# A change to a kernel

A Trainium2 kernel in raw Bass. Each change is traced through the code before it is run; then its result is given, and at the end why.

## The inputs

The reference program's inputs, by name, type and shape:

~~~text
L0_attn_x: float32 [16, 512, 128]
L0_attn_norm1_w: float32 [128]
L0_attn_in_proj_w: float32 [548, 128]
L0_attn_conv_w: float32 [288, 4]
L0_attn_conv_b: float32 [288]
L0_attn_A_log: float32 [4, 16]
L0_attn_dt_bias: float32 [4]
L0_attn_D: float32 [4]
L0_attn_out_proj_w: float32 [128, 256]
L0_attn_norm2_w: float32 [128]
L0_attn_gate_w: float32 [352, 128]
L0_attn_up_w: float32 [352, 128]
L0_attn_down_w: float32 [128, 352]
L0_ffn_weight_q: int8 [128, 128]
L0_ffn_weight_scale: float32 [128]
L0_ffn_bias: float32 [128]
~~~

## The kernel

This version passes the check below. Parts that the changes do not touch are left out, as marked.

~~~python
from contextlib import ExitStack
import numpy as np
import concourse.bass as bass
from concourse import mybir
ALU = mybir.AluOpType
ACT = mybir.ActivationFunctionType
AX = mybir.AxisListType
F32 = mybir.dt.float32
BF16 = mybir.dt.bfloat16
I8 = mybir.dt.int8
I32 = mybir.dt.int32
P = 128
NB, SEQ = 16, 512
BP = 2
PAIRS = NB // BP
T = BP * SEQ
NT = T // P
CB = SEQ // P
# ... lines 19 to 23 left out
SUB = 32
NSUB = P // SUB
TAPS = 4
BCW = T // 4
LANES_IN = 16 * 2 * BP
ROUND = 1.5 * 2.0 ** 23
TWO_PI = 6.283185
BIG = 1e35
SEM_DMA = 16
# ... lines 33 to 37 left out
MID, OWN, NR = 4, 20, 24
def reused(engine, sem, n):
    if not (isinstance(n, int) and n == 0):
        engine.wait_ge(sem, n)
def build(nc, x, w_in, w_rep, w_gu, w_out, w_down, w_q, cols, rows, out):
    x_t = x.rearrange("b (c p) d -> (b c) p d", p=P)
    out_t = out.rearrange("b (c p) d -> (b c) p d", p=P)
    with ExitStack() as ctx:
# ... lines 46 to 49 left out
        def sems(names):
            return [ctx.enter_context(nc.semaphore(n)) for n in names.split()]
# ... lines 52 to 65 left out
        quarter = sb("quarter", [P, 1])
        nquarter = sb("nquarter", [P, 1])
        mhalf = sb("mhalf", [P, NT])
        eps = sb("eps", [P, 2, NT])
        turn = sb("turn", [P, 1])
        part = sb("part", [P, 3, NT])
        xa = sb("xa", [P, NT, P])
        xf = sb("xf", [P, NT, P])
        xnx = sb("xnx", [P, 4, NT, P + 1])
        xr = sb("xr", [P, NT, P])
# ... lines 76 to 78 left out
        bst = sb("bst", [P, NT, 6])
        mv = sb("mv", [P, NT, 3])
        xscl = sb("xscl", [P, 3, NT])
        st = sb("st", [P, 8, NT])
# ... lines 83 to 88 left out
        bc = sb("bc", [P, BCW])
        bcs = sb("bcs", [P, BCW])
# ... lines 91 to 98 left out
        rk = sb("rk", [P, SEQ + 1])
        trig = sb("trig", [P, 3, SEQ + 1])
# ... lines 101 to 103 left out
        kk = sb("kk", [P, 2, SEQ])
        qq = sb("qq", [P, 2, SEQ])
        rx = sb("rx", [P, CB, NR])
        rt = sb("rt", [P, NT, NR])
        kc = sb("kc", [P, NT, P])
# ... lines 109 to 111 left out
        ke = sb("ke", [P, NT, P])
# ... lines 113 to 121 left out
        W0 = ps("W0", [P, T])
        W1 = ps("W1", [P, T])
        W2 = ps("W2", [P, T])
        X = ps("X", [P, SEQ])
# ... lines 126 to 141 stand in the diff
         own_exp, rx_ready, rt_in, rho_ready, k_dt, k_b, k_parts, q_c, q_parts, kc_in, qf_in,
         ncos_ready, qd_ready, qa_ready, qc_ready, q0_ready, ke_ready) = sems(
            "sp_min sp_exp sp_ln dt_ready x2 lg_ready sr_steps atan_in atan turns "
            "th_ready th_round frac sin_ready fabs cos_ready big_ready own_diff block_diff "
            "own_exp rx_ready rt_in rho_ready k_dt k_b k_parts q_c q_parts kc_in qf_in "
            "ncos_ready qd_ready qa_ready qc_ready q0_ready ke_ready")
        (keT_mm, keT_ready, g_mm, gs_ready, within_mm, ku_mm, state, o_mm, skip_added, yg_ready, out_mm, h_ready,
         h_sq, h_rstd, hn_ready, hnT_mm, hnT_ready, gu_mm, gsilu, ff_ready, down_mm, rest_mm,
         gq_mm, g_scaled, g_wscaled, g_bias, g_ready, s_ready, sg_done, part_ready, res_ready) = sems(
# ... lines 151 to 156 left out
        FIRST = SEM_DMA * len(first_loads)
        LATER = SEM_DMA * len(later_loads)
        POOL_SET_FIRST = 13
# ... lines 160 to 163 left out
        def xn_of(m):
            return xnx[:, m % 4, :, 0:P]
# ... lines 166 to 173 left out
        def has_cur(k):
            return not isinstance(k, int) or k >= 0
        def has_next(k):
            return not isinstance(k, int) or k + 1 < PAIRS
        def has_norm(k):
            return not isinstance(k, int) or k + 2 < PAIRS
        def has_load(k):
            return not isinstance(k, int) or k + 3 < PAIRS
        def chunks(a):
            return a.rearrange("p (c t) -> p c t", t=P) if len(a.shape) == 2 else a.rearrange("p b (c t) -> p (b c) t", t=P)
        @block.sync
# ... lines 185 to 191 stand in the diff
                sp_.dma_start(to, frm).then_inc(later_in, SEM_DMA)
# ... lines 193 to 199 stand in the diff
                        sp_.dma_start(to[phase::2, CB * b:CB * b + CB], part(frm[HL * b:HL * b + HL], phase)).then_inc(sem, SEM_DMA)
            def stage(k, par):
                n = k + 1
                if has_next(k):
                    sp_.wait_ge(rx_ready, n + 1)
# ... lines 205 to 214 stand in the diff
                if not isinstance(k, int) or k > 0:
                    for b in range(BP):
                        sp_.wait_ge(res_ready, 2 * k - 1 + b)
                        sp_.dma_start(tokens(out_t, k - 1, CB * b, CB), xf[:, CB * b:CB * b + CB]).then_inc(out_done, SEM_DMA)
                    sp_.wait_ge(out_done, SEM_DMA * BP * k)
                sp_.dma_start(xf[:], tokens(x_t, k)).then_inc(xf_in, SEM_DMA)
                if not has_next(k):
                    for i, (first, n_) in enumerate(((0, CB), (CB, CB // 2), (CB + CB // 2, CB // 2))):
                        sp_.wait_ge(res_ready, 2 * k + 1 + i)
                        sp_.dma_start(tokens(out_t, k, first, n_), xf[:, first:first + n_]).then_inc(out_done, SEM_DMA)
# ... lines 225 to 227 left out
        def _(pool):
            TT = nc.gpsimd.tensor_tensor
# ... lines 230 to 241 left out
            def join_halves(m):
                pool.wait_ge(stats, NT * (m + 1))
                reused(pool, xn_ready, NT * m)
                even, odd = bst[:, :, 0:3], bst[:, :, 3:6]
                TT(mv[:, :, 0], even[:, :, 1], odd[:, :, 1], ALU.add).then_inc(halves, 1)
                TT(mv[:, :, 1], even[:, :, 1], odd[:, :, 1], ALU.subtract).then_inc(halves, 1)
                TT(mv[:, :, 2], even[:, :, 2], odd[:, :, 2], ALU.add).then_inc(halves, 1)
                pool.wait_ge(halves, 3 * m)
                TT(mv[:, :, 0:3:2], mv[:, :, 0:3:2], part[:, 0:2, :].rearrange("p i c -> p c i"), ALU.mult).then_inc(joined, 1)
                TT(mv[:, :, 1], mv[:, :, 1], mv[:, :, 1], ALU.mult).then_inc(joined, 1)
                pool.wait_ge(joined, 4 * m - 2)
                TT(mv[:, :, 1], mv[:, :, 1], part[:, 2, :], ALU.mult).then_inc(joined, 1)
                pool.wait_ge(joined, 4 * m - 1)
# ... lines 255 to 269 stand in the diff
                TT(st[:, 2, :], st[:, 1, :], st[:, 1, :], ALU.mult).then_inc(r1_t, 1)
                pool.wait_ge(r1_t, 3 * m + 1)
                TT(st[:, 3, :], st[:, 2, :], mv[:, :, 1], ALU.mult).then_inc(r1_t, 1)
                pool.wait_ge(r1_t, 3 * m + 2)
                TT(st[:, 3, :], st[:, 3, :], eps[:, 1, :], ALU.add).then_inc(r1_t, 1)
                pool.wait_ge(r1_t, 3 * m + 3)
                TT(st[:, 4, :], st[:, 3, :], mhalf[:], ALU.pow).then_inc(r1, 1)
# ... lines 277 to 280 left out
            def scale_and_bias(k):
                gk = g_of(k)
                pool.wait_ge(g_scaled, NT * (k + 1))
                TT(gk[:], gk[:], row[:, R_WS, :].unsqueeze(1).broadcast_to([P, NT, P]), ALU.mult).then_inc(g_wscaled, 1)
                pool.wait_ge(g_wscaled, k + 1)
                TT(gk[:], gk[:], row[:, R_BIAS, :].unsqueeze(1).broadcast_to([P, NT, P]), ALU.add).then_inc(g_bias, 1)
            def gate_sums(k):
                pool.wait_ge(g_ready, k + 1)
                for b in range(BP):
                    cc = slice(CB * b, CB * b + CB)
# ... lines 291 to 297 stand in the diff
                    TT(xf[:, cc], g[:, cc], xf[:, cc], ALU.add).then_inc(res_ready, 1)
            def last_stage(k):
                for b in range(BP):
# ... lines 301 to 307 stand in the diff
                        pool.wait_ge(hn_ready, 2 * k + 2)
                    pool.wait_ge(res_ready, 2 * k)
                    TT(g[:, cc], xa[:, cc], xn_of(k)[:, cc], ALU.mult).then_inc(sg_done, 1)
# ... lines 311 to 322 stand in the diff
                    sub = "p c (k t) -> p c k t"
                    mids = big[:, :, SUB // 2::SUB]
                    own = mids.unsqueeze(3).broadcast_to([P, CB, NSUB, SUB])
                    TT(ekq[:, 0].rearrange(sub, t=SUB), big[:, :, 0:P].rearrange(sub, t=SUB), own, ALU.subtract).then_inc(own_diff, 1)
                    TT(ekq[:, 1].rearrange(sub, t=SUB), own, big[:, :, 1:].rearrange(sub, t=SUB), ALU.subtract).then_inc(own_diff, 1)
                    reused(pool, rt_in, LANES_IN * n)
                    starts, ends = big[:, :, 0:P:SUB], big[:, :, SUB::SUB]
                    mid_to_end = rx[:, :, MID:OWN].rearrange("p c (i j) -> p c i j", j=NSUB)
                    TT(mid_to_end, mids.unsqueeze(3).broadcast_to([P, CB, NSUB, NSUB]),
                       ends.unsqueeze(2).broadcast_to([P, CB, NSUB, NSUB]), ALU.subtract).then_inc(block_diff, 1)
                    TT(rx[:, :, 0:MID], big[:, :, 0:1].broadcast_to([P, CB, NSUB]), ends, ALU.subtract).then_inc(block_diff, 1)
# ... lines 334 to 340 stand in the diff
                    results(k - 1)
                    last_stage(k)
                    return
                if has_cur(k):
# ... lines 345 to 347 left out
                    for b in range(BP):
                        factors_of_h(k, b)
                    if k > 0:
                        pool.wait_ge(hn_ready, 2 * k + 2)
                        results(k - 1)
# ... lines 353 to 362 stand in the diff
                    TT(q0b, qf[:].rearrange(blocks, t=SUB), rt[:, :, OWN:].unsqueeze(3).broadcast_to([P, NT, NSUB, SUB]), ALU.mult).then_inc(qa_ready, 1)
                    pool.wait_ge(qa_ready, n + 1)
                    reused(pool, g_mm, 2 * NH * n)
                    for i in range(NSUB - 1):
# ... lines 367 to 372 stand in the diff
                    if not has_cur(k):
                        norm_factors(2)
                if has_cur(k):
                    scale_and_bias(k)
                    if has_load(k):
                        norm_factors(k + 3)
# ... lines 379 to 382 left out
        def _(pe):
# ... lines 384 to 390 left out
            def spread_bc(W, sel, which):
                for j in range(4):
                    b, half = divmod(j, 2)
                    i_ = mm(W[HL * b:HL * b + HL, SEQ * half + BCW * which:SEQ * half + BCW * which + BCW],
# ... lines 395 to 402 stand in the diff
                        i_ = transpose(W[b][:, P * j:P * j + P], xr[:, CB * b + j, :], ident)
                    i_.then_inc(xrT_mm, 1)
            def front_bc(m, par):
                pe.wait_ge(xrT_ready, 2 * m + 2)
                for j in range(4):
                    b, t0 = divmod(BCW * j, SEQ)
                    i_ = mm(Y[32 * j:32 * j + 32, 0:BCW + TAPS - 1], win[:, 2 * DI:2 * DI + 2 * NS],
                            xrT[:, par, b, t0:t0 + BCW + TAPS - 1], start=True, stop=True)
                i_.then_inc(bc_mm, 1)
# ... lines 412 to 425 left out
            def scores(k, b, c_):
                W = (W1, W2)[c_]
                last = [None, None]
                for j in range(CB):
                    for i in range(NSUB):
                        s0 = SUB * i
                        for e in range(2):
                            r = slice(32 * (2 * c_ + e), 32 * (2 * c_ + e) + 32)
                            last[e] = mm(W[s0:s0 + SUB, SEQ * e + P * j + s0:SEQ * e + P * j + P],
                                         kc[r, CB * b + j, s0:s0 + SUB], qc[r, CB * b + j, i, s0:], start=True, stop=True)
                last[0].then_inc(g_mm, 1)
                last[1].then_inc(g_mm, 1)
# ... lines 438 to 468 left out
            def output_projection(k, par, b):
                W = (Y, W0)[b]
# ... lines 471 to 538 left out
            def last_stage(k, par):
# ... lines 540 to 590 left out
                for i in range(2):
                    for j in range(CB // 2 * i, CB // 2 * i + CB // 2):
                        for f in range(3):
                            w = FT[f]
                            i_ = mm((Y[:], W1[:])[i][:, P * j:P * j + P], ff[0:w, f, SEQ + P * j:SEQ + P * j + P], wd[0:w, f, :],
                                    start=(f == 0), stop=(f == 2))
                    i_.then_inc(down_mm, 1)
            def keep_busy(W, n):
                for _ in range(n):
# ... lines 600 to 607 stand in the diff
            def decays_to_compact(n, W):
                pe.wait_ge(bcn_ready, n + 1)
                spread_bc(W, row[:, R_SEL, 0:HL], 0)
                spread_bc(W, selc, 1)
            def sum_squares(n):
                pe.wait_ge(bc_sq, n + 1)
                mm(Y[:, 0:BCW], row[:, R_ONES, :], bcs[:], start=True, stop=True).then_inc(ss_mm, 1)
            def quantised_to_features(n):
                pe.wait_ge(xq_ready, n + 1)
                pe.wait_ge(ss_ln, 4 * n + 1)
# ... lines 618 to 620 left out
            def parts_in_place(n):
                pe.wait_ge(kc_in, LANES_IN * (n + 1))
                pe.wait_ge(qd_ready, n + 1)
# ... lines 624 to 641 stand in the diff
                front_dt(1, 1)
                pe.wait_ge(sz_ready, 1)
                for b in range(BP):
                    z_last(0, 0, b, W0[:, SEQ * b:SEQ * b + SEQ])
# ... lines 646 to 657 stand in the diff
                if not has_cur(k):
                    first_stage()
                    return
# ... lines 661 to 663 left out
                pe.wait_ge(uT_ready, 2 * k + 2)
                scores(k, 0, 1)
                pe.wait_ge(xrT_ready, 2 * n + 2)
# ... lines 667 to 751 left out
                if has_norm(k):
                    pe.wait_ge(bc_conv, 3 * (k + 2) + 3)
# ... lines 754 to 756 left out
                parts_in_place(n)
                pe.wait_ge(uT_ready, 2 * n + 1)
                scores(n, 0, 0)
                pe.wait_ge(ff_ready, 3 * k + 3)
                down_rest(k)
            stages(stage)
# ... lines 763 to 776 stand in the diff
                A(keT[:], chunks(Y[:, 0:P * (CB - 1)]), ACT.Copy).then_inc(keT_ready, 1)
            def evacuate_u(n, half, W):
                act.wait_ge(uT_mm, 2 * n + half + 1)
                A(uT[:, CB * half:CB * half + CB, :], W[:].rearrange("p (c d) -> p c d", d=DI), ACT.Copy).then_inc(uT_ready, 1)
            def squares(k, b):
                act.wait_ge(h_ready, 2 * k + b + 1)
                for j in range(CB * b, CB * b + CB):
                    A(hnx[:, j, :], xnx[:, k % 4, j, :], ACT.Square, accum_out=hst[:, 0, j:j + 1]).then_inc(h_sq, 1)
# ... lines 785 to 787 left out
            def scale_quantised(k, b):
# ... lines 789 to 791 left out
                W = X if b == 0 and not has_next(k) else Y
                for j in range(CB):
                    A(g_of(k)[:, CB * b + j, :], W[:, P * j:P * j + P], ACT.Copy,
                      scale=xscl[:, k % 3, CB * b + j:CB * b + j + 1]).then_inc(g_scaled, 1)
# ... lines 796 to 801 left out
            def chunk_decays(n):
                act.wait_ge(rt_in, LANES_IN * (n + 1))
                reused(act, state, 2 * n)
                over = rt[:, :, NSUB - 1].rearrange("p (b j) -> p b j", j=CB)[:, :, 1:CB - 1]
                A(rho[:, :, :, 1:], over.unsqueeze(2).broadcast_to([P, BP, DH, CB - 2]), ACT.Copy).then_inc(rho_ready, 1)
            def place_own_queries(n):
                act.wait_ge(qf_in, LANES_IN * (n + 1))
                reused(act, g_mm, 2 * NH * n)
                A(q_own, qf[:].rearrange("p c (k t) -> p c k t", t=SUB), ACT.Copy).then_inc(qd_ready, 1)
            def last_tap(n, c_, par):
                act.wait_ge(u_mm, 2 * n + c_ + 1)
                A(u[:, par, c_, :], (W2 if n == 0 and c_ else W1)[:], ACT.Identity, bias=c(C_CB + c_),
                  scale=c(C_CW + TAPS * c_ + TAPS - 1)).then_inc(u_tap, 1)
# ... lines 815 to 818 left out
            def front_tap(m):
                act.wait_ge(bc_mm, m + 1)
                reused(act, bcn_ready, m)
                A(bc[:], Y[:, TAPS - 1:TAPS - 1 + BCW], ACT.Identity, bias=c(C_BCB), scale=c(C_BCW + TAPS - 1)).then_inc(bc_tap, 1)
            def silu_bc(m):
                act.wait_ge(bc_conv, 3 * m + 3)
                A(bc[:], bc[:], ACT.Silu).then_inc(bc_silu, 1)
                act.wait_ge(bc_silu, m + 1)
                A(bcs[:], bc[:], ACT.Square).then_inc(bc_sq, 1)
            def softplus(m):
                act.wait_ge(sp_min, m + 1)
# ... lines 830 to 840 stand in the diff
                A(sr[:], sr[:], ACT.Ln, bias=1.0).then_inc(sr_steps, 1)
                act.wait_ge(sr_steps, 3 * n + 2)
                A(sr[:], sr[:], ACT.Exp, scale=-1.0).then_inc(sr_steps, 1)
            def norms_of_bc(n):
                for i, (fn, arg) in enumerate(((ACT.Ln, {"bias": floor[:]}), (ACT.Exp, {"scale": 0.5}), (ACT.Ln, {"bias": tiny[:]}),
                                               (ACT.Exp, {"scale": -1.0}))):
                    if i == 0:
                        act.wait_ge(ss_mm, n + 1)
                    else:
                        act.wait_ge(ss_ln, 4 * n + i)
                    A(bcs[:], Y[:, 0:BCW] if i == 0 else bcs[:], fn, **arg).then_inc(ss_ln, 1)
            def evacuate_quantised(n, par):
                act.wait_ge(xqT_mm, n + 1)
                A(xqT[:, par, :], Yb, ACT.Copy).then_inc(xqT_ready, 1)
            def half_angles(n):
                act.wait_ge(atan_in, n + 1)
                A(sr[:], sr[:], ACT.Arctan).then_inc(atan, 1)
                act.wait_ge(atan, n + 1)
                A(sr[:], sr[:], ACT.Copy, scale=2.0 / TWO_PI).then_inc(turns, 1)
            def sines(n, absolute):
                act.wait_ge(frac, n + 1)
                reused(act, q_parts, n)
                A(trig[:, 0], th[:], ACT.Sin, scale=TWO_PI).then_inc(sin_ready, 1)
# ... lines 864 to 873 stand in the diff
                    A(xn_of(m)[:, j, :], xa[:, j, :], ACT.Identity, bias=st[:, 6, j:j + 1],
                      scale=st[:, 1, j:j + 1]).then_inc(xn_ready, 1)
            def silu_u(n, par, c_):
                act.wait_ge(u_conv, 6 * n + 3 * c_ + 3)
                A(u[:, par, c_, :], u[:, par, c_, :], ACT.Silu).then_inc(u_ready, 1)
            def silu_z(n, W):
                act.wait_ge(z_mm, 3 * n + (2 if n else 1))
                A(sz[:, 0, :], W[:], ACT.Silu).then_inc(sz_ready, 1)
            def silu_z_last(n, b, W):
# ... lines 883 to 912 stand in the diff
                    silu_z_last(0, b, W0[:, SEQ * b:SEQ * b + SEQ])
                evacuate_u(0, 0, W1)
                evacuate_u(0, 1, W2)
                evacuate_keys(0, 0)
                act.preload_act_table_set("natural_log_exp_and_others")
# ... lines 918 to 939 left out
            def stage(k, par):
                n, nxt = k + 1, 1 - par
                has_n = has_next(k)
                if not has_cur(k):
                    first_stage()
                    return
# ... lines 946 to 951 stand in the diff
                own_decays(n)
                block_decays(n)
                act.preload_act_table_set("trig_and_small")
                evacuate_quantised(n, nxt)
                half_angles(n)
                if has_norm(k):
# ... lines 958 to 1003 left out
                if not has_norm(k):
                    silu_g(k)
            stages(stage)
        @block.vector
# ... lines 1008 to 1029 stand in the diff
                dve.wait_ge(r1, m + 1)
                reused(dve, xrT_mm, 2 * m)
                V.tensor_tensor(xr[:], xn_of(m), st[:, 4, :].unsqueeze(2).broadcast_to([P, NT, P]), ALU.mult).then_inc(xr_ready, 1)
            def token_maxima(m):
                V.tensor_reduce(st[:, 5, :], xn_of(m), AX.X, ALU.max, apply_absolute_value=True).then_inc(amax, 1)
            def token_scales(m):
                dve.wait_ge(amax, m + 1)
                V.tensor_scalar(xscl[:, m % 3, :], st[:, 5, :], 1e-6, 1.0 / 127.0, ALU.max, ALU.mult).then_inc(xscale, 1)
                dve.wait_ge(xscale, m + 1)
                V.reciprocal(st[:, 7, :], xscl[:, m % 3, :]).then_inc(rxs, 1)
# ... lines 1040 to 1048 left out
            def convolve(n, par, c_, W, taps=range(TAPS - 1)):
                dve.wait_ge(u_tap, 2 * n + c_ + 1)
                for i in taps:
                    sh = TAPS - 1 - i
                    if i:
                        dve.wait_ge(u_conv, 6 * n + 3 * c_ + i)
                    uv = u[:, par, c_, :].rearrange("p (b t) -> p b t", b=BP)[:, :, sh:]
                    V.scalar_tensor_tensor(uv, W[:].rearrange("p (b t) -> p b t", b=BP)[:, :, 0:SEQ - sh],
                                           c(C_CW + TAPS * c_ + i), uv, ALU.mult, ALU.add).then_inc(u_conv, 1)
# ... lines 1058 to 1084 left out
            def add_mixer(k, par, b):
                cc = slice(CB * b, CB * b + CB)
                dve.wait_ge(out_mm, 2 * k + b + 1)
                V.tensor_tensor(xn_of(k)[:, cc], chunks((Y[:], W0[:, 0:SEQ])[b]), xn_of(k)[:, cc], ALU.add).then_inc(h_ready, 1)
            def add_down(k, b):
                cc = slice(CB * b, CB * b + CB)
                dve.wait_ge(down_mm, 2 * k + b + 1)
                V.tensor_tensor(xn_of(k)[:, cc], chunks(W0[:])[:, cc], xn_of(k)[:, cc], ALU.add).then_inc(s_ready, 1)
            def scale_later_weights():
                dve.wait_ge(later_in, LATER)
                V.tensor_scalar(wgu[:], wgu[:], c(C_N2), float(np.sqrt(P)), ALU.mult, ALU.mult).then_inc(scaled_later, 1)
                dve.wait_ge(alog_set, 1)
                V.tensor_tensor(selc[:], row[:, R_SEL, HL:], row[:, R_ALOG, 0:HL], ALU.mult).then_inc(scaled_later, 1)
            def rms_normalise_h(k, b):
                dve.wait_ge(h_rstd, 2 * k + b + 1)
                cc = slice(CB * b, CB * b + CB)
                V.tensor_tensor(hn[:, cc], xn_of(k)[:, cc], hst[:, 1, cc].unsqueeze(2).broadcast_to([P, CB, P]),
                                ALU.mult).then_inc(hn_ready, 1)
            V.memset(ones[:], 1.0).then_inc(ones_set, 1)
            V.memset(resets[:, :, 1:], 1.0).then_inc(act_set, 1)
            V.memset(resets[:, :, 0:1], 0.0).then_inc(act_set, 1)
# ... lines 1106 to 1129 stand in the diff
            def last_stage(k, par):
                def feed_half(f, b):
                    w, tt = FT[f], slice(SEQ * b, SEQ * b + SEQ)
# ... lines 1133 to 1135 left out
                def result(first, n, W, done):
                    cc = slice(first, first + n)
# ... lines 1138 to 1165 left out
            def stage(k, par):
# ... lines 1167 to 1175 left out
                def sum_decays():
                    dve.wait_ge(lg_ready, n + 1)
                    reused(dve, block_diff, 4 * n)
                    V.tensor_tensor_scan(big[:].rearrange(flat), resets[:].rearrange(flat), lgx[:].rearrange(flat), 0.0,
                                         ALU.mult, ALU.add).then_inc(big_ready, 1)
                def half_angles():
                    dve.wait_ge(sr_steps, 3 * n + 3)
                    V.scalar_tensor_tensor(sr[:], dt[:], omega[:], sr[:], ALU.mult, ALU.mult).then_inc(atan_in, 1)
# ... lines 1184 to 1197 left out
                def halves(a):
# ... lines 1199 to 1205 left out
                def keys():
# ... lines 1207 to 1209 left out
                    V.tensor_tensor(kk[:], trig[:, 0:2, 0:SEQ], kb[:].unsqueeze(1).broadcast_to([P, 2, SEQ]), ALU.mult).then_inc(k_parts, 1)
                def key_steps():
                    dve.wait_ge(own_exp, n + 1)
                    V.scalar_tensor_tensor(kb[:], ekq[:, 0].rearrange(flat), BIG, dt[:], ALU.min, ALU.mult).then_inc(k_dt, 1)
                def query_base(WB):
                    V.scalar_tensor_tensor(halves(qm[:]), halves(ekq[:, 1].rearrange(flat)), BIG, spread(WB, 1), ALU.min, ALU.mult).then_inc(q_c, 1)
                def queries():
                    dve.wait_ge(q_c, n + 1)
                    dve.wait_ge(ncos_ready, n + 1)
# ... lines 1219 to 1243 stand in the diff
                    token_maxima(1)
                    token_scales(1)
                    token_stats(2)
# ... lines 1247 to 1354 left out
~~~

## The check

Each version is built for the chip and then run in the instruction-level simulator with its race detector on. The run must end, and the outputs must be finite and agree with the reference within bounds. A version can fail by a data race, a semaphore race, a deadlock, NaN or inf, wrong values, a read of memory that it has not written, or a refusal by the build. The simulator fills memory that was never written with NaN and refuses most reads of bytes that still belong to an earlier tile.

## Change 1, to the kernel above

~~~diff
--- before.py
+++ after.py
@@ -126,16 +126,16 @@
         Xc = X[:, 0:DH * (CB - 1)].rearrange("p (d j) -> p d j", j=CB - 1)
         Y = ps("Y", [P, SEQ])
         Yb = Y[:].bitcast(BF16)
-        (first_in, later_in, xa_in, xf_in, out_done,
+        (first_in, later_in, xa_half, xa_in, xf_in, out_done,
          pool_set, scaled_first, scaled_later, alog_set, ones_set, act_set,
-         stats, halves, joined, mean_var, rstd_t, rstd, r1_t, r1, xn_ready, shift, amax, xscale, rxs, xr_ready, xs_t, xq_ready) = sems(
-            "first_in later_in xa_in xf_in out_done pool_set scaled_first scaled_later alog_set ones_set act_set "
-            "stats halves joined mean_var rstd_t rstd r1_t r1 xn_ready shift amax xscale rxs xr_ready xs_t xq_ready")
+         stats, halves, joined, mean_var, rstd_t, rstd, r1_t, r1, xn_ready, shift, amax, xscale, rxs, xr_half, xr_ready, xs_t, xq_ready) = sems(
+            "first_in later_in xa_half xa_in xf_in out_done pool_set scaled_first scaled_later alog_set ones_set act_set "
+            "stats halves joined mean_var rstd_t rstd r1_t r1 xn_ready shift amax xscale rxs xr_half xr_ready xs_t xq_ready")
         (xrT_mm, xrT_ready, xqT_mm, xqT_ready, dt_mm, u_mm, bc_mm, ss_mm, z_mm, rep_mm, uT_mm,
-         u_tap, u_conv, u_ready, bc_tap, bc_conv, bc_silu, bc_sq, ss_ln, bcn_ready,
+         u_tap, u_conv, u_ready, bc_tap, bc_conv, bc_sigmoid, bc_silu, bc_sq, ss_ln, bcn_ready,
          sz_ready, uT_ready) = sems(
             "xrT_mm xrT_ready xqT_mm xqT_ready dt_mm u_mm bc_mm ss_mm z_mm rep_mm uT_mm "
-            "u_tap u_conv u_ready bc_tap bc_conv bc_silu bc_sq ss_ln bcn_ready "
+            "u_tap u_conv u_ready bc_tap bc_conv bc_sigmoid bc_silu bc_sq ss_ln bcn_ready "
             "sz_ready uT_ready")
         (sp_min, sp_exp, sp_ln, dt_ready, x2, lg_ready, sr_steps, atan_in, atan, turns,
          th_ready, th_round, frac, sin_ready, fabs, cos_ready, big_ready, own_diff, block_diff,
@@ -185,7 +185,9 @@
         def _(sp_):
             def tokens(t, q, first=0, n=NT):
                 return t[bass.ds(q * NT + first, n)].rearrange("c p d -> p c d")
-            sp_.dma_start(xa[:], tokens(x_t, 0)).then_inc(xa_in, SEM_DMA)
+            for b in range(BP):
+                sp_.dma_start(xa[:, CB * b:CB * b + CB], tokens(x_t, 0, CB * b, CB)).then_inc((xa_half, xa_in)[b], SEM_DMA)
+            sp_.dma_start(xf[:], tokens(x_t, 1)).then_inc(xf_in, SEM_DMA)
             for to, frm in first_loads:
                 sp_.dma_start(to, frm).then_inc(first_in, SEM_DMA)
             for to, frm in later_loads:
@@ -193,7 +195,6 @@
             def load_x(m):
                 sp_.wait_ge(xn_ready, NT * m)
                 sp_.dma_start(xa[:], tokens(x_t, m)).then_inc(xa_in, SEM_DMA)
-            load_x(1)
             def lanes(to, frm, part, sem):
                 for phase in range(2):
                     for b in range(BP):
@@ -205,10 +206,15 @@
                     lanes(rt, rx, lambda a, phase: a, rt_in)
                     if has_cur(k) and has_load(k):
                         load_x(k + 3)
-                    sp_.wait_ge(k_parts, n + 1)
-                    lanes(kc, kk, lambda a, phase: a[:, 1 - phase].rearrange("p (c t) -> p c t", t=P), kc_in)
+                    def key_lanes():
+                        sp_.wait_ge(k_parts, n + 1)
+                        lanes(kc, kk, lambda a, phase: a[:, 1 - phase].rearrange("p (c t) -> p c t", t=P), kc_in)
+                    if has_cur(k):
+                        key_lanes()
                     sp_.wait_ge(q_parts, n + 1)
                     lanes(qf, qq, lambda a, phase: a[:, phase].rearrange("p (c t) -> p c t", t=P), qf_in)
+                    if not has_cur(k):
+                        key_lanes()
                 if not has_cur(k):
                     load_x(k + 3)
                     return
@@ -255,15 +261,12 @@
                 TT(mv[:, :, 1], mv[:, :, 1], mv[:, :, 2], ALU.add).then_inc(joined, 1)
                 pool.wait_ge(joined, 4 * m)
             def norm_factors(m):
-                if m == 0:
-                    pool.wait_ge(mean_var, NT)
-                else:
-                    join_halves(m)
+                join_halves(m)
                 TT(st[:, 0, :], mv[:, :, 1], eps[:, 0, :], ALU.add).then_inc(rstd_t, 1)
                 pool.wait_ge(rstd_t, m + 1)
                 TT(st[:, 1, :], st[:, 0, :], mhalf[:], ALU.pow).then_inc(rstd, 1)
                 pool.wait_ge(rstd, m + 1)
-                if m:
+                if m > 1:
                     TT(st[:, 6, :], mv[:, :, 0], st[:, 1, :], ALU.mult).then_inc(shift, 1)
             def rms_factors(m):
                 reused(pool, xr_ready, m)
@@ -291,7 +294,7 @@
                     pool.wait_ge(s_ready, 2 * k + b + 1)
                     TT(g[:, cc], g[:, cc], xn_of(k)[:, cc], ALU.mult).then_inc(sg_done, 1)
             def results(k):
-                pool.wait_ge(xf_in, SEM_DMA * (k + 1))
+                pool.wait_ge(xf_in, SEM_DMA * (k + 2))
                 for b in range(BP):
                     cc = slice(CB * b, CB * b + CB)
                     pool.wait_ge(sg_done, 2 * k + b + 1)
@@ -301,7 +304,7 @@
                     cc = slice(CB * b, CB * b + CB)
                     factors_of_h(k, b)
                     pool.wait_ge(g_ready, k + 1)
-                    pool.wait_ge(xf_in, SEM_DMA * (k + 1))
+                    pool.wait_ge(xf_in, SEM_DMA * (k + 2))
                     if b == 0:
                         pool.wait_ge(yg_ready, 4 * k + 4)
                     else:
@@ -311,12 +314,16 @@
                     pool.wait_ge(sg_done, 2 * k + b + 1)
                     TT(xf[:, cc], g[:, cc], xf[:, cc], ALU.add).then_inc(part_ready, 1)
             pool.wait_ge(pool_set, POOL_SET_FIRST)
-            norm_factors(0)
-            rms_factors(0)
+            pool.wait_ge(rstd, 1)
+            TT(st[:, 2, :], st[:, 1, :], st[:, 1, :], ALU.mult).then_inc(r1_t, 1)
+            pool.wait_ge(r1_t, 1)
+            TT(st[:, 3, :], st[:, 2, :], mv[:, :, 1], ALU.mult).then_inc(r1_t, 1)
+            pool.wait_ge(r1, 1)
             def stage(k, par):
                 n = k + 1
                 if not has_cur(k):
                     norm_factors(1)
+                    rms_factors(1)
                 if has_next(k):
                     pool.wait_ge(big_ready, n + 1)
                     reused(pool, q_c, n)
@@ -334,7 +341,7 @@
                     pool.wait_ge(block_diff, 4 * n + 2)
                     TT(rx[:, :, OWN:], starts, mids, ALU.subtract).then_inc(block_diff, 1)
                     nc.gpsimd.tensor_scalar(rx[:, :, MID:OWN], rx[:, :, MID:OWN], 0.0, None, ALU.min).then_inc(block_diff, 1)
-                if has_norm(k):
+                if has_cur(k) and has_norm(k):
                     rms_factors(k + 2)
                 if not has_next(k):
                     gate_sums(k - 1)
@@ -353,10 +360,13 @@
                 if has_next(k):
                     blocks = "p c (k t) -> p c k t"
                     pool.wait_ge(rt_in, LANES_IN * (n + 1))
-                    pool.wait_ge(kc_in, LANES_IN * (n + 1))
-                    reused(pool, keT_mm, 2 * n)
-                    to_end = rt[:, :, MID + NSUB - 1:OWN:NSUB].unsqueeze(3).broadcast_to([P, NT, NSUB, SUB])
-                    TT(ke[:].rearrange(blocks, t=SUB), kc[:].rearrange(blocks, t=SUB), to_end, ALU.mult).then_inc(ke_ready, 1)
+                    def keys_to_ends():
+                        pool.wait_ge(kc_in, LANES_IN * (n + 1))
+                        reused(pool, keT_mm, 2 * n)
+                        to_end = rt[:, :, MID + NSUB - 1:OWN:NSUB].unsqueeze(3).broadcast_to([P, NT, NSUB, SUB])
+                        TT(ke[:].rearrange(blocks, t=SUB), kc[:].rearrange(blocks, t=SUB), to_end, ALU.mult).then_inc(ke_ready, 1)
+                    if has_cur(k):
+                        keys_to_ends()
                     pool.wait_ge(qf_in, LANES_IN * (n + 1))
                     reused(pool, o_mm, 4 * n)
                     q0b = q0[:].rearrange(blocks, t=SUB)
@@ -367,6 +377,8 @@
                         later = rt[:, :, MID + NSUB * i + i:MID + NSUB * i + NSUB - 1]
                         TT(qc[:, :, i, SUB * (i + 1):].rearrange(blocks, t=SUB), q0b[:, :, i + 1:, :],
                            later.unsqueeze(3).broadcast_to([P, NT, NSUB - 1 - i, SUB]), ALU.mult).then_inc(qc_ready, 1)
+                    if not has_cur(k):
+                        keys_to_ends()
                     pool.wait_ge(qc_ready, 3 * (n + 1))
                     TT(q0b[:, :, 1:, :], q0b[:, :, 1:, :], rt[:, :, 0:NSUB - 1].unsqueeze(3).broadcast_to([P, NT, NSUB - 1, SUB]),
                        ALU.mult).then_inc(q0_ready, 1)
@@ -395,8 +407,11 @@
                             sel[32 * j:32 * j + 32, :], bcn[32 * j:32 * j + 32, :], start=True, stop=True)
                 i_.then_inc(rep_mm, 1)
             def front_tokens(m, W, scaled=0):
-                pe.wait_ge(xr_ready, m + 1)
+                if m:
+                    pe.wait_ge(xr_ready, m + 1)
                 for b in range(BP):
+                    if not m:
+                        pe.wait_ge((xr_half, xr_ready)[b], 1)
                     if b:
                         reused(pe, g_scaled, scaled)
                     for j in range(CB):
@@ -600,8 +615,7 @@
                     mm(W, ones[:, 0:P], ones[:], start=True, stop=True)
             pe.wait_ge(ones_set, 1)
             keep_busy(W0[:, 0:SEQ], 9)
-            pe.wait_ge(scaled_first, 2)
-            pe.wait_ge(act_set, 7)
+            pe.wait_ge(first_in, FIRST)
             pe.wait_ge(pool_set, POOL_SET_FIRST)
             def z_last(n, par, b, W):
                 mm(W, win[:, P:DI], xrT[:, par, b, TAPS - 1:], start=True, stop=True).then_inc(z_mm, 1)
@@ -624,18 +638,25 @@
                 pe.wait_ge(qc_ready, 3 * (n + 1))
             def first_stage():
                 front_tokens(0, (W2[:, 0:SEQ], W2[:, SEQ:T]))
-                front_bc(0, 0)
+                pe.wait_ge(scaled_first, 2)
+                pe.wait_ge(xrT_ready, 2)
                 front_dt(0, 0)
                 project(W1, win[:, DI:DI + P], 0, u_mm)
+                front_bc(0, 0)
                 project(W2, win[:, DI + P:2 * DI], 0, u_mm)
+                keep_busy(W0[:, 0:SEQ], 4)
                 sum_squares(0)
+                pe.wait_ge(act_set, 7)
+                keep_busy(W0[:, 0:SEQ], 1)
                 quantised_to_features(0)
                 pe.wait_ge(later_in, LATER)
                 pe.wait_ge(scaled_later, 2)
                 decays_to_compact(0, W0)
+                pe.wait_ge(dt_ready, 1)
+                keep_busy(X[:], 3)
                 pe.wait_ge(q_c, 1)
                 project(W0, win[:, 0:P], 0, z_mm)
-                pe.wait_ge(dt_ready, 1)
+                keep_busy(X[:], 2)
                 pe.wait_ge(xqT_ready, 1)
                 front_tokens(1, (X, Y))
                 front_bc(1, 1)
@@ -646,12 +667,12 @@
                 pe.wait_ge(u_ready, 2)
                 u_to_tokens(0, 0, 0, W1)
                 u_to_tokens(1, 0, 0, W2)
+                pe.wait_ge(uT_ready, 1)
+                parts_in_place(0)
+                scores(0, 0, 0)
                 pe.wait_ge(bc_conv, 6)
                 pe.wait_ge(ke_ready, 1)
                 keys_to_tokens(0, 0)
-                pe.wait_ge(uT_ready, 1)
-                parts_in_place(0)
-                scores(0, 0, 0)
             def stage(k, par):
                 n, nxt = k + 1, 1 - par
                 has_n = has_next(k)
@@ -763,14 +784,20 @@
         @block.scalar
         def _(act):
             A = nc.scalar.activation
+            act.preload_act_table_set("natural_log_exp_and_others")
+            act.wait_ge(pool_set, POOL_SET_FIRST)
+            act.wait_ge(mean_var, NT)
+            A(st[:, 0, :], mv[:, :, 1], ACT.Ln, bias=eps[:, 0, 0:1]).then_inc(rstd_t, 1)
+            act.wait_ge(rstd_t, 1)
+            A(st[:, 1, :], st[:, 0, :], ACT.Exp, scale=-0.5).then_inc(rstd, 1)
+            act.wait_ge(r1_t, 2)
+            A(st[:, 3, :], st[:, 3, :], ACT.Ln, bias=eps[:, 1, 0:1]).then_inc(r1_t, 1)
+            act.wait_ge(r1_t, 3)
+            A(st[:, 4, :], st[:, 3, :], ACT.Exp, scale=-0.5).then_inc(r1, 1)
             act.wait_ge(first_in, FIRST)
-            act.preload_act_table_set("natural_log_exp_and_others")
             A(omega[:], c(C_ALOG), ACT.Exp, scale=0.5).then_inc(act_set, 1)
             A(row[:, R_ALOG, :], row[:, R_ALOG, :], ACT.Exp, scale=-0.5).then_inc(alog_set, 1)
             A(identb[:], ident, ACT.Copy).then_inc(act_set, 1)
-            act.wait_ge(pool_set, POOL_SET_FIRST)
-            act.wait_ge(ones_set, 1)
-            act.wait_ge(act_set, 7)
             def evacuate_keys(k, b):
                 act.wait_ge(keT_mm, 2 * k + b + 1)
                 reused(act, ku_mm, 2 * k + b)
@@ -830,11 +857,12 @@
                 A(dt[:], dt[:], ACT.Exp).then_inc(sp_exp, 1)
                 act.wait_ge(sp_exp, m + 1)
                 A(dt[:], dt[:], ACT.Ln, bias=1.0).then_inc(sp_ln, 1)
-            def root_of_steps(n):
+            def log_decays(n):
                 act.wait_ge(dt_ready, n + 1)
                 A(lg, chunks(dt[:]), ACT.Square, scale=omega[:]).then_inc(x2, 1)
                 act.wait_ge(x2, n + 1)
                 A(lg, lg, ACT.Ln, bias=1.0).then_inc(lg_ready, 1)
+            def root_of_steps(n):
                 act.wait_ge(lg_ready, n + 1)
                 A(chunks(sr[:]), lg, ACT.Exp, scale=0.5).then_inc(sr_steps, 1)
                 act.wait_ge(sr_steps, 3 * n + 1)
@@ -864,10 +892,13 @@
                 if absolute:
                     A(rk[:], th[:], ACT.Abs).then_inc(fabs, 1)
                 act.wait_ge(fabs, n + 1)
-                A(trig[:, 1], rk[:], ACT.Sin, scale=-TWO_PI, bias=quarter[:]).then_inc(cos_ready, 1)
+                if absolute:
+                    A(trig[:, 1], rk[:], ACT.Sin, scale=-TWO_PI, bias=quarter[:]).then_inc(cos_ready, 1)
                 A(trig[:, 2], rk[:], ACT.Sin, scale=TWO_PI, bias=nquarter[:]).then_inc(ncos_ready, 1)
+                if not absolute:
+                    A(trig[:, 1], rk[:], ACT.Sin, scale=-TWO_PI, bias=quarter[:]).then_inc(cos_ready, 1)
             def normalise(m):
-                act.wait_ge(shift, m)
+                act.wait_ge(shift, m - 1)
                 if m > 3:
                     act.wait_ge(sg_done, 2 * (m - 3))
                 for j in range(NT):
@@ -883,30 +914,36 @@
                 act.wait_ge(z_mm, 3 * n + 2 + b)
                 A(sz[:, 1, SEQ * b:SEQ * b + SEQ], W, ACT.Silu).then_inc(sz_ready, 1)
             def first_stage():
-                act.preload_act_table_set("silu_and_others")
                 front_tokens(0, 0, (W2[:, 0:SEQ], W2[:, SEQ:T]))
-                front_tap(0)
-                silu_bc(0)
-                act.preload_act_table_set("natural_log_exp_and_others")
                 softplus(0)
                 last_tap(0, 0, 0)
+                act.wait_ge(act_set, 7)
+                log_decays(0)
+                front_tap(0)
                 root_of_steps(0)
-                norms_of_bc(0)
+                act.wait_ge(bc_conv, 3)
+                A(bcs[:], bc[:], ACT.Exp, scale=-1.0).then_inc(bc_sigmoid, 1)
+                act.wait_ge(bc_sigmoid, 1)
+                A(bcs[:], bcs[:], ACT.Ln, bias=1.0).then_inc(bc_sigmoid, 1)
+                act.wait_ge(bc_sigmoid, 2)
+                A(bcs[:], bcs[:], ACT.Exp, scale=-1.0).then_inc(bc_sigmoid, 1)
+                act.wait_ge(bc_silu, 1)
+                A(bcs[:], bc[:], ACT.Square).then_inc(bc_sq, 1)
                 own_decays(0)
                 block_decays(0)
+                norms_of_bc(0)
                 act.preload_act_table_set("trig_and_small")
                 half_angles(0)
+                evacuate_quantised(0, 0)
                 last_tap(0, 1, 0)
-                evacuate_quantised(0, 0)
                 sines(0, False)
-                chunk_decays(0)
-                normalise(1)
                 act.preload_act_table_set("silu_and_others")
+                silu_z(0, W0)
                 silu_u(0, 0, 0)
                 front_tokens(1, 1, (X, Y))
-                silu_z(0, W0)
+                place_own_queries(0)
+                chunk_decays(0)
                 front_tap(1)
-                place_own_queries(0)
                 silu_u(0, 0, 1)
                 silu_bc(1)
                 for b in range(BP):
@@ -946,6 +983,7 @@
                 if not has_n:
                     last_stage(k)
                     return
+                log_decays(n)
                 root_of_steps(n)
                 norms_of_bc(n)
                 evacuate_keys(k, 1)
@@ -1008,22 +1046,39 @@
         def _(dve):
             V = nc.vector
             def token_stats(m):
-                dve.wait_ge(xa_in, SEM_DMA * (m + 1))
-                if m == 1:
-                    dve.wait_ge(mean_var, NT)
-                elif m:
-                    dve.wait_ge(halves, 3 * (m - 1))
-                for j in range(NT):
-                    V.bn_stats(bst[:, j, :], xa[:, j, :]).then_inc(stats, 1)
+                frm = xf if m == 1 else xa
+                for b in range(BP):
+                    if m == 0:
+                        dve.wait_ge((xa_half, xa_in)[b], SEM_DMA)
+                    elif b == 0:
+                        if m == 1:
+                            dve.wait_ge(xf_in, SEM_DMA)
+                            dve.wait_ge(mean_var, NT)
+                        else:
+                            dve.wait_ge(xa_in, SEM_DMA * m)
+                            dve.wait_ge(halves, 3 * (m - 1))
+                    for j in range(CB * b, CB * b + CB):
+                        V.bn_stats(bst[:, j, :], frm[:, j, :]).then_inc(stats, 1)
                 if m == 0:
-                    dve.wait_ge(stats, NT)
                     V.memset(turn[:], 0.0)
                     for j in range(NT):
+                        dve.wait_ge(stats, j + 1)
                         V.bn_aggr(mv[:, j, 0:2], bst[:, j, :]).then_inc(mean_var, 1)
-            def normalise(m):
-                dve.wait_ge(rstd, m + 1)
+            def normalise_first(b):
+                dve.wait_ge(rstd, 1)
+                for j in range(CB * b, CB * b + CB):
+                    V.tensor_scalar(xn_of(0)[:, j, :], xa[:, j, :], mv[:, j, 0:1], st[:, 1, j:j + 1], ALU.subtract,
+                                    ALU.mult).then_inc(xn_ready, 1)
+            def rms_normalise_first(b):
+                cc = slice(CB * b, CB * b + CB)
+                dve.wait_ge(xn_ready, CB * b + CB)
+                dve.wait_ge(r1, 1)
+                V.tensor_tensor(xr[:, cc], xn_of(0)[:, cc], st[:, 4, cc].unsqueeze(2).broadcast_to([P, CB, P]),
+                                ALU.mult).then_inc((xr_half, xr_ready)[b], 1)
+            def normalise_second():
+                dve.wait_ge(rstd, 2)
                 for j in range(NT):
-                    V.tensor_scalar(xn_of(m)[:, j, :], xa[:, j, :], mv[:, j, 0:1], st[:, 1, j:j + 1], ALU.subtract,
+                    V.tensor_scalar(xn_of(1)[:, j, :], xf[:, j, :], mv[:, j, 0:1], st[:, 1, j:j + 1], ALU.add,
                                     ALU.mult).then_inc(xn_ready, 1)
             def rms_normalise(m):
                 dve.wait_ge(xn_ready, NT * (m + 1))
@@ -1106,24 +1161,27 @@
             V.memset(rho[:], 0.0).then_inc(act_set, 1)
             V.memset(th[:], 0.0).then_inc(act_set, 1)
             token_stats(0)
+            for b in range(BP):
+                normalise_first(b)
+                rms_normalise_first(b)
             dve.wait_ge(first_in, FIRST)
             V.tensor_scalar(win[:], win[:], c(C_N1), None, ALU.mult).then_inc(scaled_first, 1)
             V.tensor_scalar(wrep[:], wrep[:], c(C_N1), None, ALU.mult).then_inc(scaled_first, 1)
             V.tensor_copy(wq[:], wq8[:].bitcast(I8)).then_inc(act_set, 1)
-            normalise(0)
-            rms_normalise(0)
             dve.wait_ge(ones_set, 1)
             dve.wait_ge(act_set, 7)
-            token_maxima(0)
-            token_scales(0)
-            def front(m):
+            def front_taps(m):
                 dve.wait_ge(bc_tap, m + 1)
                 for i in range(TAPS - 1):
                     if i:
                         dve.wait_ge(bc_conv, 3 * m + i)
                     V.scalar_tensor_tensor(bc[:], Y[:, i:i + BCW], c(C_BCW + i), bc[:], ALU.mult, ALU.add).then_inc(bc_conv, 1)
+            def cap_steps(m):
                 dve.wait_ge(dt_mm, m + 1)
                 V.tensor_scalar(dt[:], X[:], c(C_DTB), 40.0, ALU.add, ALU.min).then_inc(sp_min, 1)
+            def front(m):
+                front_taps(m)
+                cap_steps(m)
             def steps(m):
                 dve.wait_ge(sp_ln, m + 1)
                 V.scalar_tensor_tensor(dt[:], X[:], c(C_DTB), dt[:], ALU.add, ALU.max).then_inc(dt_ready, 1)
@@ -1219,25 +1277,33 @@
                     reused(dve, qf_in, LANES_IN * n)
                     V.tensor_tensor(qq[:], trig[:, 0::2, 1:], qm[:].unsqueeze(1).broadcast_to([P, 2, SEQ]), ALU.mult).then_inc(q_parts, 1)
                 if not cur:
+                    token_stats(1)
+                    cap_steps(0)
+                    token_maxima(0)
+                    steps(0)
+                    convolve(0, 0, 0, W1, range(1))
+                    sum_decays()
+                    front_taps(0)
+                    scale_later_weights()
+                    half_angles()
+                    dve.wait_ge(bc_sigmoid, 3)
+                    V.tensor_tensor(bc[:], bc[:], bcs[:], ALU.mult).then_inc(bc_silu, 1)
+                    token_scales(0)
                     quantise(0)
-                    front(0)
-                    token_stats(1)
-                    steps(0)
-                    scale_later_weights()
                     round_quantised(0)
-                    sum_decays()
-                    half_angles()
-                    convolve(0, 0, 0, W1)
+                    key_steps()
+                    convolve(0, 0, 0, W1, range(1, 2))
                     normalise_bc()
-                    key_steps()
                     angles()
                     angle_fractions()
                     dve.wait_ge(frac, 1)
                     V.scalar_tensor_tensor(rk[:], th[:], -1.0, th[:], ALU.mult, ALU.max).then_inc(fabs, 1)
                     key_base(W0)
                     query_base(W0)
+                    queries()
                     keys()
-                    queries()
+                    convolve(0, 0, 0, W1, range(2, 3))
+                    normalise_second()
                     rms_normalise(1)
                     convolve(0, 0, 1, W2)
                     front(1)
~~~

### Trace

1. Hunks in order.
- Semaphores: xa_half, xr_half and bc_sigmoid are added.
- SP: xa is loaded in two halves, xf gets pair 1, load_x(1) goes, and q lanes precede k lanes in the first stage.
- Pool norm: m = 0 leaves norm_factors; st[:, 6]/shift starts at m = 2.
- Pool results/last_stage: xf_in target becomes k + 2.
- Pool start: the r1 chain is shared with ACT; rms_factors(1) moves up.
- Pool first stage: ke is made after qc.
- PE: front_tokens takes halves; first_stage is reordered, with keep_busy on W0 and X; scores(0,0,0) precedes keys_to_tokens.
- ACT: Ln/Exp make st rows 1 and 4; SiLU of B/C is built from Exp/Ln; log_decays is split off; first stage reordered; normalise(1) removed.
- DVE: token_stats, normalise_first, rms_normalise_first, normalise_second; front is split; first stage reordered.

2. xa counts. Pair 0 gives xa_half 16 and xa_in 16. load_x(2) brings xa_in to 32 and token_stats(2) waits `SEM_DMA * m` = 32; load_x(3) gives 48 and m = 3 waits 48. DVE reads half 0 after xa_half and half 1 after xa_in, each with one DMA behind it. load_x(2) waits xn_ready 16, past all eight reads of xa by normalise_first. Counts agree.

3. xf counts. Pair 1 gives 16, stage k adds 16, so stage 0 reaches 32 and results(0) waits 16·2. At k = 7 the target is 144, with 1 + 8 loads. Can stage 0's load overwrite xf under normalise_second? SP issues it after load_x(2), which sits behind `sp_.wait_ge(xn_ready, NT * m)` = 16, reached only when normalise_second ends; token_stats(1) is earlier still, because rstd 2 needs join_halves(1), which waits stats 16. Closed by that wait.

4. Start chain. bn_aggr waits stats j + 1 and raises mean_var to 8; ACT waits 8 and pool_set 13, then Ln (rstd_t 1) and Exp (rstd 1). Pool waits rstd 1, writes st 2 (r1_t 1) and st 3 (2); ACT takes Ln at 2 (3) and Exp at 3 (r1 1); Pool waits r1 1. With m = 1, norm_factors waits rstd_t 2 and rstd 2; rms_factors waits r1_t 4, 5, 6 and leaves r1 2. No count is off. The two bias operands are [P, 1] slices of eps, legal on ACT, and eps previously served Pool behind the same pool_set wait.

5. Reuse of mv and st for m = 1. join_halves(1) waits xn_ready 8, past normalise_first's reads of mv and st[:, 1]. Pool's own st 3 read of mv, and ACT's reads, lie before r1 1. rms_factors(1) rewrites st[:, 4] after xr_ready 1, which only half 1 of rms_normalise_first raises; half 0 precedes it on VectorE, whose queue the Trainium skill calls strict FIFO. join_halves(2) waits xn_ready 16, past normalise_second.

6. Sign of the second normalisation: does `ALU.add` suit mv[:, 0]? For m > 1, ACT uses bias st 6 = mv0·rstd with scale rstd, so mv0 after join_halves holds minus the mean. (x + mv0)·rstd matches. For m = 0, bn_aggr gives the plain mean and normalise_first subtracts. Shift: m = 2 gives 1 and normalise(2) waits m − 1 = 1.

7. PE start. The wait on scaled_first moves behind front_tokens(0), which reads only xr and ident; first_in FIRST covers ident. `pe.wait_ge(scaled_first, 2)` and `pe.wait_ge(xrT_ready, 2)` stand before front_dt, so win and wrep are scaled, and W2 is evacuated before project writes it. act_set is 2 resets + rho + th + wq + omega + identb = 7; the wait comes before quantised_to_features. Nothing printed before it on PE consumes those.

8. keep_busy targets. W0 has no reader before decays_to_compact. X is read by cap_steps and steps(0); `pe.wait_ge(dt_ready, 1)` precedes keep_busy(X). The second X burst also precedes front_tokens(1), on PE itself. No bank is shared with a reader.

9. SiLU of B/C. ACT waits bc_conv 3, writes bcs three times with bc_sigmoid 1, 2, 3; DVE multiplies after 3 and raises bc_silu 1; ACT squares after it. exp(−ln(1 + exp(−x))) is the sigmoid. silu_bc(1) waits bc_silu 2, consistent. Y: front_tap, then the taps, then sum_squares behind bc_sq. All of ACT's functions up to the trig preload are Exp, Ln, Square, Copy and Identity.

10. First-stage waits for a cycle. ACT: softplus needs cap_steps; log_decays needs steps(0); front_tap needs front_bc, which has no new wait; root_of_steps; sigmoid needs front_taps. DVE runs cap_steps, steps, one tap (u_tap 1), sum_decays, front_taps, half_angles (sr_steps 3), product: each follows an earlier ACT item. own_decays needs Pool's own_diff after big_ready; Pool's earlier norm_factors(1) needs token_stats(1), the first DVE item. key_steps then gets own_exp; norms_of_bc gets ss_mm after bc_sq.

11. Second half of it. evacuate_quantised needs round_quantised, issued before key_steps. last_tap(0,1) and sines follow; angles need turns, already issued. silu_z needs z_mm 1, behind q_c 1 (query_base) and dt_ready. queries need ncos, keys the later cosine. silu_u needs u_conv 3, its third tap after keys. front_tokens(1) needs xr_ready 2: normalise_second (rstd 2) and rms_normalise(1). place_own_queries needs qf_in, after q_parts. token_stats(2) needs load_x(2), whose xn_ready 16 is past. No cycle.

12. Lane reorder. queries now raises q_parts before keys reads trig; does sines(1), waiting q_parts 1, overwrite trig early? It first waits frac 2, which follows the next stage's angle work, while keys(0) is an earlier DVE instruction in a FIFO queue. The producer lines of frac are left out, though DVE itself waits on it before fabs. The wait inside keys is left out too.

13. ke after qc. Pool waits kc_in, then writes ke; PE waits ke_ready 1 only before keys_to_tokens, now last. scores(0,0,0) writes W1 after uT_ready 1, with kc_in and qc_ready 3 in parts_in_place. kc and rt are rewritten only after rx_ready 2, which needs Pool's block_diff of stage 0, issued after ke and q0. Taps on W1 split as range(1), (1,2), (2,3) wait u_conv 1 and 2. Good.

14. Weighing. No fault was met. The riskiest new access is xf serving pair 1 before its first residual load; load_x's wait for xn_ready 16 closes it. The remaining doubt is in omitted lines around trig and quantise. The forecast is a pass.

Verdict before the run: it passes the check (chance of passing: 82 in 100).

### Result

The version passed the check. It also gave the right result on a Trainium2 chip.

## Why change 1 passed

A near version failed with a semaphore race:

~~~text
SemaphoreRace: DVE (I-5158) waits for semaphore $102 xa_in >= 16, which can be met by SP (I-52) (incremented it to 16) and also by SP (I-53) (incremented it to 32): on hardware the wait may pass after either.
~~~

From that version to this one:

~~~diff
--- before.py
+++ after.py
@@ -127,8 +127,8 @@
         Y = ps("Y", [P, SEQ])
         Yb = Y[:].bitcast(BF16)
-        (first_in, later_in, xa_in, xf_in, out_done,
+        (first_in, later_in, xa_half, xa_in, xf_in, out_done,
          pool_set, scaled_first, scaled_later, alog_set, ones_set, act_set,
          stats, halves, joined, mean_var, rstd_t, rstd, r1_t, r1, xn_ready, shift, amax, xscale, rxs, xr_half, xr_ready, xs_t, xq_ready) = sems(
-            "first_in later_in xa_in xf_in out_done pool_set scaled_first scaled_later alog_set ones_set act_set "
+            "first_in later_in xa_half xa_in xf_in out_done pool_set scaled_first scaled_later alog_set ones_set act_set "
             "stats halves joined mean_var rstd_t rstd r1_t r1 xn_ready shift amax xscale rxs xr_half xr_ready xs_t xq_ready")
         (xrT_mm, xrT_ready, xqT_mm, xqT_ready, dt_mm, u_mm, bc_mm, ss_mm, z_mm, rep_mm, uT_mm,
@@ -187,5 +187,5 @@
                 return t[bass.ds(q * NT + first, n)].rearrange("c p d -> p c d")
             for b in range(BP):
-                sp_.dma_start(xa[:, CB * b:CB * b + CB], tokens(x_t, 0, CB * b, CB)).then_inc(xa_in, SEM_DMA)
+                sp_.dma_start(xa[:, CB * b:CB * b + CB], tokens(x_t, 0, CB * b, CB)).then_inc((xa_half, xa_in)[b], SEM_DMA)
             sp_.dma_start(xf[:], tokens(x_t, 1)).then_inc(xf_in, SEM_DMA)
             for to, frm in first_loads:
@@ -1050,5 +1050,5 @@
                 for b in range(BP):
                     if m == 0:
-                        dve.wait_ge(xa_in, SEM_DMA * (b + 1))
+                        dve.wait_ge((xa_half, xa_in)[b], SEM_DMA)
                     elif b == 0:
                         if m == 1:
@@ -1056,5 +1056,5 @@
                             dve.wait_ge(mean_var, NT)
                         else:
-                            dve.wait_ge(xa_in, SEM_DMA * (m + 1))
+                            dve.wait_ge(xa_in, SEM_DMA * m)
                             dve.wait_ge(halves, 3 * (m - 1))
                     for j in range(CB * b, CB * b + CB):
~~~

The easiest place to break is the load of pair 0, split into two DMAs that SP issues back to back. The near version raised xa_in for both. DVE waited for xa_in >= 16 before reading half 0, and the message says that wait "can be met by SP (I-52) (incremented it to 16) and also by SP (I-53) (incremented it to 32)". The pair is named; that these are the two half loads is likely, since they alone raise xa_in to 16 and 32 there.

The Trainium skill's page on DMA gives the mechanism. A DMA's +1s come from engines that finish independently, so two DMAs in flight on one semaphore can together reach 16 before the first has landed. It asks for one semaphore per in-flight slot.

Here `.then_inc((xa_half, xa_in)[b], SEM_DMA)` and `dve.wait_ge((xa_half, xa_in)[b], SEM_DMA)` give each half its own. xa_in now holds 16 after pair 0 rather than 32, so `dve.wait_ge(xa_in, SEM_DMA * m)` waits 32 for pair 2 instead of 48. That next load waits `sp_.wait_ge(xn_ready, NT * m)` = 16, far past DVE's wait for 16, so no later load can meet it. Pair 1 goes to xf on xf_in.

The trace in hindsight. Step 2 decided it: "each with one DMA behind it", with xa_in 16, 32, 48 recounted correctly. 

Step 14 named the early xf load as the riskiest access. That access holds through xn_ready 16, but the near version shows that the split xa load was the place that broke.

Step 12 rested partly on left-out lines: the producers of frac and the wait inside keys. Step 13 took on trust that rx_ready 2 needs block_diff; the raising line is not printed. Step 6 inferred the sign of mv0 from its use on ACT, since the values in part are left out. The correct outputs, in the simulator and on the chip, settle that sign; the pass also bears out the order around trig and ke for the schedules that were run.

To carry over. When one load is split into several DMAs in flight together, check that each part which is waited on separately has its own semaphore. Then recount every later wait on the semaphore that is kept.
